# A change to a kernel

A Trainium2 kernel in Tile. Each change is traced through the code before it is run; then its result is given, and at the end why.

## The inputs

From the reference program:

~~~python
kernel_name = 'mk_prb_d2_jaxref_r8_9703f1'
~~~

The reference program's inputs, by name, type and shape:

~~~text
L0_attn_x: float32 [4, 256, 512]
L0_attn_Wq_d: float32 [512, 12]
L0_attn_bq_d: float32 [12]
L0_attn_W_qk: float32 [12, 128]
L0_attn_b_qk: float32 [128]
L0_attn_Wkv_d: float32 [512, 4]
L0_attn_bkv_d: float32 [4]
L0_attn_Wv_u: float32 [4, 512]
L0_attn_bv_u: float32 [512]
L0_attn_Wo: float32 [512, 512]
L0_attn_bo: float32 [512]
L0_ffn_W_gate: float16 [1792, 512]
L0_ffn_W_up: float16 [1792, 512]
L0_ffn_W_down: float16 [512, 1792]
L1_attn_in_proj_w: float32 [512, 2048]
L1_attn_conv_w: float32 [1024, 4]
L1_attn_conv_b: float32 [1024]
L1_attn_x_proj_w: float32 [64, 1024]
L1_attn_dt_proj_w: float32 [1024, 32]
L1_attn_dt_bias: float32 [1024]
L1_attn_A_log: float32 [1024, 16]
L1_attn_D_param: float32 [1024]
L1_attn_out_proj_w: float32 [512, 1024]
L1_attn_dt_ln_w: float32 [32]
L1_attn_B_ln_w: float32 [16]
L1_attn_C_ln_w: float32 [16]
L1_ffn_base_W: float32 [512, 512]
L1_ffn_router_W: float32 [8, 512]
L1_ffn_lora_A: float32 [8, 512, 16]
L1_ffn_lora_B: float32 [8, 16, 512]
~~~

## The kernel

This version passes the check below. Parts that the changes do not touch are left out, as marked.

~~~python
from contextlib import ExitStack
import concourse.bass as bass
import concourse.tile as tile
from concourse import mybir
from concourse._compat import with_exitstack
F16 = mybir.dt.float16
F32 = mybir.dt.float32
F32R = mybir.dt.float32r
AF = mybir.ActivationFunctionType
ALU = mybir.AluOpType
AX = mybir.AxisListType
PSUM = bass.MemoryType.PSUM
DRAM = bass.MemoryType.DRAM
P = 128
B, S, D = 4, 256, 512
T = B * S
NTB = T // P
HC = D // P
NH, KVL, QL = 32, 4, 12
M = 1792
MC = M // P
DIN, NST, KC, RK = 1024, 16, 4, 32
DC = DIN // P
NE, LR = 8, 16
NG = 4
NB = P // NG
LN_EPS = 1e-5
RMS_EPS = 1e-6
C_ID, C_REP, C_MK, C_MQ, C_REV, C_BLK, C_END = 0, 128, 256, 260, 264, 280, 344
V_CW, V_CB, V_DB, V_AL, V_D, V_END = 0, 4, 5, 6, 22, 23
# ... lines 31 to 55 left out
):
    nc = tc.nc
    mm = nc.tensor.matmul
    ctx.enter_context(tc.manual_schedule())
    keep = ctx.enter_context(tc.tile_pool(name="keep", bufs=1))
    x = keep.tile([P, NTB, D], F32, name="x")
    cst = keep.tile([P, C_END], F32, name="cst")
    def load_block(tb, eng):
        eng.dma_start(x[:, tb, :], x_d[tb * P : (tb + 1) * P, :])
    load_block(0, nc.scalar)
# ... lines 66 to 71 left out
    eps = keep.tile([P, 3], F32, name="eps")
# ... lines 73 to 76 left out
    psmm = ctx.enter_context(tc.tile_pool(name="psmm", bufs=3, space=PSUM))
    ps0 = ExitStack()
    pssc = ps0.enter_context(tc.tile_pool(name="pssc", bufs=2, space=PSUM))
    psav = ps0.enter_context(tc.tile_pool(name="psav", bufs=1, space=PSUM))
    pre = ctx.enter_context(tc.tile_pool(name="pre", bufs=1, side="right"))
    att = ExitStack()
    ap1 = att.enter_context(tc.tile_pool(name="att", bufs=1, side="right"))
    wlat = ap1.tile([P, HC, 40], F32, name="wlat")
    nc.sync.dma_start(wlat[:, :, 0:32], wlat_d[:, :, 0:32])
    nc.sync.dma_start(wlat[:, :, 32:40], wlat_d[:, :, QL : QL + 8])
    wqk = ap1.tile([QL, 1 + 2 * P], F32, name="wqk")
    nc.sync.dma_start(wqk, wqk_d)
    blat = ap1.tile([P, 3], F32, name="blat")
    nc.sync.dma_start(blat, blat_d)
    mat = l0.enter_context(tc.tile_pool(name="mat", bufs=1))
    m_att = mat.tile([P, 2, D], F32, name="m_att")
    live = {}
    fold = ExitStack()
    make = fold.enter_context(tc.tile_pool(name="fold", bufs=1))
    bo = mat.tile([1, D + P], F32, name="bo")
    idh = ident.rearrange("p (g h r) -> p g h r", g=4, h=4)
    zq = make.tile([P, 4, 4 + P], F32, name="zq")
    nc.gpsimd.memset(zq, 0.0)
    zs = make.tile([40, 4, P], F32, name="zs")
    nc.gpsimd.memset(zs, 0.0)
    zz = make.tile([40, S], F32, name="zz")
    nc.gpsimd.memset(zz, 0.0)
    selq = ap1.tile([P, 4, 4 + P], F32R, name="selq")
    selk = ap1.tile([40, 4, P], F32R, name="selk")
    ks = ap1.tile([40, S], F32R, name="ks")
    mask = ap1.tile([P, 8], F32, name="mask")
    zk = ap1.tile([P, NTB, 56], F32, name="zk")
    nc.gpsimd.memset(zk, 0.0)
    mpl2 = []
    for i in range(2):
        t = ap1.tile([P, 2, 4, 32], F32, name=f"mpl{i}")
# ... lines 113 to 133 left out
    def masks():
        nc.vector.tensor_reduce(
            mask, ident.rearrange("p (h r) -> p r h", h=4)[:, 16:24, :], AX.X, ALU.add
        )
        nc.vector.tensor_scalar_mul(mask, mask, -1.0)
    def fold_load():
        live["wvt"] = ffn.tile([P, 4, P], F32, tag="g", name="wvt", bufs=2)
        nc.sync.dma_start(live["wvt"], wvt_d)
        live["wo"] = ap1.tile([P, 4, D], F32, tag="pe", name="wo", bufs=2)
        nc.sync.dma_start(live["wo"], wo_d)
        nc.sync.dma_start(bo, bo_d)
    def fold_att(hf):
        wvt, wo = live["wvt"], live["wo"]
        pm = psmm.tile([P, D], F32, tag="mm", name="pm")
        for c in range(2):
            mm(pm, lhsT=wvt[:, 2 * hf + c, :], rhs=wo[:, 2 * hf + c, :],
               start=(c == 0), stop=(c == 1 and hf == 1))
        if hf == 0:
            mm(pm, lhsT=bo[:, D : D + P], rhs=bo[:, 0:D], start=False, stop=True)
        nc.scalar.copy(m_att[:, hf, :], pm)
    tok = {}
    def ln_begin(th):
        tok[th] = (
            ap1.tile([P, HC, 512], F32, tag="pe", name="xnT", bufs=2),
            tuple(ffn.tile([P, HC, 512], F32R, tag=f"x{n}", name=f"x{n}") for n in ("hi", "lo")),
            ap1.tile([P, 4, 2], F32, tag="ln_mv", name="mv"),
            ap1.tile([P, 4], F32, tag="ln_rs", name="rs"),
        )
    def ln_stats(th, i):
        mv = tok[th][2]
        st = ap1.tile([P, 6], F32, tag="ln_st", name="st", bufs=2)
        nc.vector.bn_stats(st, x[:, 4 * th + i, :])
        nc.vector.bn_aggr(mv[:, i, :], st)
    def ln_root(th, i, n):
        mv, rs = tok[th][2:]
        nc.scalar.activation(rs[:, i : i + n], mv[:, i : i + n, 1], AF.Sqrt, bias=eps[:, 0:1])
    def ln_scale(th, i, n):
        mv, rs = tok[th][2:]
        nc.vector.reciprocal(rs[:, i : i + n], rs[:, i : i + n])
        for k in range(i, i + n):
            xn = ap1.tile([P, D], F32, tag="ln_xn", name="xn", bufs=2)
            nc.vector.tensor_scalar(
                xn, x[:, 4 * th + k, :], mv[:, k, 0:1], rs[:, k : k + 1], ALU.subtract, ALU.mult
            )
            tok[th, k] = xn
    def ln_turn(th, i):
        xnT, (hi, lo) = tok[th][:2]
        pt = psmm.tile([P, HC, P], F32, tag="mm", name="pt")
        for hc in range(HC):
            nc.tensor.transpose(pt[:, hc, :], tok[th, i][:, hc * P : (hc + 1) * P], ident)
        w = slice(i * P, (i + 1) * P)
        nc.scalar.copy(hi[:, :, w], pt)
        nc.scalar.copy(xnT[:, :, w], pt)
        tok[th, i] = pt
    def ln_rest(th, i):
        hi, lo = tok[th][1]
        w = slice(i * P, (i + 1) * P)
        nc.vector.tensor_tensor(lo[:, :, w], tok[th, i], hi[:, :, w].bitcast(F32), ALU.subtract)
    xns, first_ln = {}, {}
    def pre_stats(i):
        if i == 0:
            first_ln["mv"] = ap1.tile([P, 4, 2], F32, tag="ln_mv", name="mv")
            first_ln["rs"] = ap1.tile([P, 4], F32, tag="ln_rs", name="rs")
        st = ap1.tile([P, 6], F32, tag="ln_st", name="st", bufs=2)
        nc.vector.bn_stats(st, x[:, i, :])
        nc.vector.bn_aggr(first_ln["mv"][:, i, :], st)
    def pre_scale():
        mv, rs = first_ln["mv"], first_ln["rs"]
        nc.scalar.activation(rs[:, 0:2], mv[:, 0:2, 1], AF.Sqrt, bias=eps[:, 0:1])
        nc.scalar.preload_act_table_set("exp_and_others")
        nc.vector.reciprocal(rs[:, 0:2], rs[:, 0:2])
        for i in range(2):
            first_ln[i] = ap1.tile([P, D], F32, tag="ln_xn", name="xn", bufs=2)
            nc.vector.tensor_scalar(
                first_ln[i], x[:, i, :], mv[:, i, 0:1], rs[:, i : i + 1], ALU.subtract, ALU.mult
            )
    def pre_turn(i):
        if i == 0:
            xns[0] = pre.tile([P, HC, S], F32, tag="xn1T", name="xn1T")
        pt = psmm.tile([P, HC, P], F32, tag="mm", name="pt")
        for hc in range(HC):
            nc.tensor.transpose(pt[:, hc, :], first_ln[i][:, hc * P : (hc + 1) * P], ident)
        nc.vector.tensor_copy(xns[0][:, :, i * P : (i + 1) * P], pt)
    qs, kms = {}, {}
    def latents(b):
        xnT = tok[b // 2][0][:, :, b % 2 * S : (b % 2 + 1) * S]
        pl = psmm.tile([P, 2, S], F32, tag="mm", name="pl")
        for hc in range(HC):
            mm(pl[:40, 0, :], lhsT=wlat[:, hc, :], rhs=xnT[:, hc, :],
               start=(hc == 0), stop=(hc == HC - 1))
        kT = ap1.tile([8, S], F32, tag="kT", name="kT")
# ... lines 225 to 227 left out
        cq = ap1.tile([P, 512], F32, tag="rd", name="cq")[:QL, 0:S]
# ... lines 229 to 231 left out
        km = ap1.tile([P, 4, S], F32R, tag="km", name="km", bufs=2)
        for h in range(2):
            p = psmm.tile([P, 2, S], F32, tag="mm", name="pkm")
# ... lines 235 to 239 left out
        pq = psmm.tile([P, 2, S], F32, tag="mm", name="pq")
        q8 = ap1.tile([P, 2, S], F32, tag="q8", name="q8")
# ... lines 242 to 249 left out
        part = [ap1.tile([P, 2, S], F32R, tag=f"q{n}", name=f"q{n}") for n in ("hi", "lo")]
        nc.scalar.copy(part[0], q8)
        nc.vector.tensor_tensor(part[1], q8, part[0].bitcast(F32), ALU.subtract)
        yield
        pz = psmm.tile([P, 2, 8], F32, tag="mm", name="pz")
# ... lines 255 to 258 left out
        qg = ap1.tile([P, 4, 2, S], F32R, tag="qg", name="qg", bufs=2)
        qs[b] = qg
        for gq in range(4):
            p = psmm.tile([P, 2, S], F32, tag="mm", name="pqg")
            for hf in range(2):
                for k in range(2):
                    mm(p[:, hf, :], lhsT=selq[:, gq, 4 - 4 * k : 4 - 4 * k + P],
                       rhs=part[k][:, hf, :], start=(k == 0), stop=(k == 1))
            (nc.scalar.copy if gq % 2 else nc.vector.tensor_copy)(qg[:, gq], p)
            yield
    def scores_max(b, j):
        gq, hf, qb = j // 4, j // 2 % 2, j % 2
        sc = pssc.tile([P, 2, 512], F32, tag="sc", name="sc")
        for hp in range(2):
            mm(sc[:, hp, :], lhsT=qs[b][:, gq, hf, qb * P : (qb + 1) * P],
               rhs=kms[b][:, 2 * hp : 2 * hp + 2, :], start=True, stop=True)
        nc.vector.tensor_reduce(
            mpl2[b % 2][:, qb, :, 16 + 2 * gq + hf].rearrange("p (a i) -> p a i", a=2),
            sc.rearrange("p a (i k) -> p a i k", i=2), AX.X, ALU.max,
        )
    def put_max(b):
        pm = psmm.tile([P, S], F32, tag="mm", name="pmT")
# ... lines 281 to 285 left out
        for gq in range(4):
            for hf in range(2):
                g = 2 * gq + hf
                q = qs[b][:, gq, hf, :]
                nc.vector.scalar_tensor_tensor(
                    q, pm, mask[:, g : g + 1], q.bitcast(F32), ALU.mult, ALU.add
                )
    avs, pes = {}, {}
    def attend(b, k, t):
        c, h4 = k // 4, k % 4
        if t == 0:
            pes[b, k] = ap1.tile([P, 4, 512], F32, tag="pe", name="pe", bufs=2)
        sc = pssc.tile([P, 2, 512], F32, tag="sc", name="scT")
        for j in range(2):
            mm(sc[:, j, :], lhsT=kms[b][:, h4, c * P : (c + 1) * P], rhs=qs[b][:, 2 * t + j],
               start=True, stop=True)
        nc.scalar.activation(pes[b, k][:, 2 * t : 2 * t + 2, :], sc, AF.Exp)
    def weigh(b, k):
        c, h4 = k // 4, k % 4
        if k == 0:
            avs[b] = psav.tile([P, 2, S], F32, tag="av", name="av")
        for gq in range(4):
            mm(avs[b][32 * gq : 32 * gq + 32].rearrange("p a b -> p (a b)"),
               lhsT=zk[:, 2 * b + c, 24 - 8 * h4 : 56 - 8 * h4], rhs=pes[b, k][:, gq, :],
               start=(c == 0 and h4 == 0), stop=(c == 1 and h4 == 3))
    def normalize(b, ff):
        o8 = ap1.tile([P, 2, S], F32, tag="q8", name="o8")
        nc.scalar.copy(o8, avs[b])
        go(ff, 3)
        pd = psmm.tile([P, 2, S], F32, tag="mm", name="pden")
        mm(pd.rearrange("p a b -> p (a b)"), lhsT=rep, rhs=o8.rearrange("p a b -> p (a b)"),
           start=True, stop=True)
        rd = ap1.tile([P, 2, S], F32, tag="rd", name="rd")
        for i in range(2):
            w = slice(i * P, (i + 1) * P)
            nc.vector.reciprocal(rd[:, :, w], pd[:, :, w])
            nc.vector.tensor_tensor(
                o8ns[b // 2][:, :, b % 2 * S + i * P : b % 2 * S + (i + 1) * P],
# ... lines 324 to 328 left out
    NW = 2 * MC
    def load_w(i):
        if i < 2 * NW:
            t = ffn.tile([P, HC, P], F32R, tag="wgu", name="wgu", bufs=4)
            nc.gpsimd.dma_start(t, wgu_d[i % NW // 2, :, i % 2])
            wgus[i] = t
    def gate_up(th):
        hi, lo = hids[th]
        xs = tok[th][1]
        for m in range(MC):
            for k in range(2):
                i = th * NW + 2 * m + k
                load_w(i + 3)
                if th == 0 and k == 0 and m % 2 == 1:
                    nc.gpsimd.dma_start(wd[:, m - 1 : m + 1, :], wd_d[:, m - 1 : m + 1, :])
                ps = psmm.tile([P, 512], F32, tag="mm", name="pg" if k == 0 else "pu")
                for hc in range(HC):
# ... lines 346 to 350 left out
                if k == 0:
                    g = ffn.tile([P, 512], F32, tag="g", name="g", bufs=2)
                    nc.scalar.activation(g, ps, AF.Tanh, scale=0.5)
                    nc.vector.scalar_tensor_tensor(g, g, 1.0, ps, ALU.add, ALU.mult)
                else:
                    nc.vector.scalar_tensor_tensor(g, g, 0.5, ps, ALU.mult, ALU.mult)
                    nc.scalar.copy(hi[:, m, :], g)
                    nc.gpsimd.tensor_tensor(lo[:, m, :], g, hi[:, m, :].bitcast(F32), ALU.subtract)
                yield
    def down(th, i):
        tb = 4 * th + i
        po = psmm.tile([P, D], F32, tag="mm", name="po")
        for hf in range(2):
            mm(po, lhsT=o8ns[th][:, hf, i * P : (i + 1) * P], rhs=m_att[:, hf, :],
               start=(hf == 0), stop=False)
        yield
        for m in range(MC):
            for j in range(2):
                mm(po, lhsT=hids[th][j][:, m, i * P : (i + 1) * P], rhs=wd[:, m, :],
                   start=False, stop=(m == MC - 1 and j == 1))
            if m < MC - 1 or th:
                yield
        if tb < 6:
            nc.vector.tensor_tensor(x[:, tb, :], x[:, tb, :], po, ALU.add)
        else:
            live["last", tb] = po
        yield
    def add_last(tb):
        nc.vector.tensor_tensor(x[:, tb, :], x[:, tb, :], live.pop(("last", tb)), ALU.add)
    def go(gen, n=1000):
        for _ in range(n):
            if next(gen, 1) == 1:
                break
    def hidden(th):
        o8ns[th] = hid.tile([P, 2, 512], F32, tag="o8n", name="o8n")
        hids[th] = tuple(
            hid.tile([P, MC, 512], F32R, tag=f"h{n}", name=f"h{n}") for n in ("hi", "lo")
        )
    def attention(b, ff, after, first, step, side=()):
# ... lines 390 to 411 left out
    ffn = att.enter_context(tc.tile_pool(name="ffn", bufs=1, side="right"))
# ... lines 413 to 431 left out
    fold_load()
    for tb in range(4, NTB):
        load_block(tb, nc.sync)
    hid = l0.enter_context(tc.tile_pool(name="hid", bufs=1))
    wd = hid.tile([P, MC, D], F32R, name="wd")
    hidden(0)
    ff = gate_up(0)
# ... lines 439 to 443 left out
    for j in range(16):
        scores_max(0, j)
        if j in (4, 8):
            fold_att(j // 8)
            go(ff, 1)
        else:
            go(ff, 2 if j % 3 else 1)
        if j % 2 == 1:
            go(second, 1)
    go(second)
    attention(0, ff, True, 8, 4)
    attention(1, ff, False, 8, 2, [(ln_begin, 1)] + [(ln_stats, 1, i) for i in range(4)]
              + [(ln_root, 1, 0, 4), (ln_scale, 1, 0, 2)])
    go(ff)
    ff = (0 for i in range(4) for _ in down(0, i))
# ... lines 459 to 478 left out
    ff = gate_up(1)
    attention(2, ff, True, 10, 4)
    attention(3, ff, False, 10, 4, [(pre_stats, 0), (pre_stats, 1), (pre_scale,), (pre_turn, 0),
                                    (pre_turn, 1)])
# ... lines 483 to 485 left out
    w1 = ctx.enter_context(tc.tile_pool(name="w1", bufs=1, side="right"))
    psx = ctx.enter_context(tc.tile_pool(name="psx", bufs=1, space=PSUM))
    psy = ctx.enter_context(tc.tile_pool(name="psy", bufs=1, space=PSUM))
    psb = ctx.enter_context(tc.tile_pool(name="psb", bufs=1, space=PSUM))
    scr = ctx.enter_context(tc.tile_pool(name="scr", bufs=4, space=DRAM))
    HALF = DC // 2
    NP = DC // 2
    NU = NST // NG
    PER = DC * NU
    xcs, nrms, dts, szs, crows = {}, {}, {}, {}, {}
    def weights(d, c0):
        t = w1.tile([P, 2, HC, P], F32, tag="w_in", name="w_in", bufs=3)
        nc.sync.dma_start(t, d[:, c0 : c0 + 2])
        return t
    w_of = {}
    t = w_of["x", 0, 0] = w1.tile([P, 2, HC, P], F32, tag="w_in", name="w_in", bufs=3)
    for i in range(2):
        nc.sync.dma_start(t[:, i], inx_d[:, i])
    vec = w1.tile([P, DC, V_END], F32, name="vec")
# ... lines 505 to 507 left out
    al = w1.tile([P, NG, DC, NST], F32, tag="u", name="al")
    xpw = w1.tile([P, DC, 64], F32, name="xpw")
    lnw = w1.tile([64, 1], F32, name="lnw")
    dtw = w1.tile([RK, DIN], F32, name="dtw")
    def load_rest():
        for n in range(NG):
            for k in range(NG):
                nc.sync.dma_start(
                    al[n * NB : (n + 1) * NB, k],
                    vec_d[k * NB : (k + 1) * NB, :, V_AL : V_AL + NST],
                )
        nc.sync.dma_start(xpw, xp_d)
        nc.sync.dma_start(lnw, lnw_d)
        nc.sync.dma_start(dtw, dtw_d)
    aneg = w1.tile([P, DC, NG, NU], F32, name="aneg")
    stack = w1.tile([P, NB], F32, name="stack")
    bcsel = w1.tile([64, 2, NU, P], F32, name="bcsel")
# ... lines 525 to 529 left out
    dgs = w1.tile([P, DC, P], F32, name="dgs")
    pads = []
    for i in range(2):
        t = w1.tile([P, 2, KC - 1 + S], F32, name=f"pad{i}")
# ... lines 534 to 536 left out
    def decay_tile(pool):
        t = pool.tile([P, NG, S], F32, name=f"decay{len(decay)}")
        nc.gpsimd.memset(t[:, :, 0:1], 0.0)
        decay.append(t)
    decay_tile(w1)
    ysum = psy.tile([P, S], F32, name="ysum")
    brow = [psb.tile([P, 2, S], F32, name=f"brow{i}") for i in range(2)]
    def odd(b):
        return act if b % 2 else w1
    def exp_set():
        nc.scalar.preload_act_table_set("natural_log_exp_and_others")
    def inv_root(out, v, e):
        nc.scalar.activation(out, v, AF.Ln, bias=e)
        nc.scalar.activation(out, out, AF.Exp, scale=-0.5)
    def norm_stats(b):
        mv = w1.tile([P, 2, 2], F32, tag="mv1", name="mv1", bufs=2)
        for i in range(2):
            st = w1.tile([P, 6], F32, tag="st1", name="st1", bufs=2)
            nc.vector.bn_stats(st, x[:, 2 * b + i, :])
            nc.vector.bn_aggr(mv[:, i, :], st)
        rs = w1.tile([P, 2], F32, tag="rsn", name="rsn", bufs=2)
        inv_root(rs, mv[:, :, 1], eps[:, 0:1])
        live["ln", b] = mv, rs
    def norm_scale(b):
        mv, rs = live["ln", b]
        sh = w1.tile([P, 2], F32, tag="sh1", name="sh1", bufs=2)
        nc.vector.scalar_tensor_tensor(sh, mv[:, :, 0], -1.0, rs, ALU.mult, ALU.mult)
        out = []
        for i in range(2):
            t = w1.tile([P, D], F32, tag="xnt", name="xnt", bufs=2)
            nc.scalar.activation(t, x[:, 2 * b + i, :], AF.Identity, bias=sh[:, i : i + 1],
                                 scale=rs[:, i : i + 1])
            out.append(t)
        live["xnt", b] = out
    def norm_turn(b, i):
        pt = psmm.tile([P, HC, P], F32, tag="mm", name="pt")
        for hc in range(HC):
            nc.tensor.transpose(pt[:, hc, :], live["xnt", b][i][:, hc * P : (hc + 1) * P], ident)
        live["pt", b, i] = pt
    act, late_w = None, {}
    def norm_copy(b, i):
        if i == 0:
            xns[b] = (act if b % 2 else pre).tile([P, HC, S], F32, tag="xn1T", name="xn1T")
        nc.scalar.copy(xns[b][:, :, i * P : (i + 1) * P], live["pt", b, i])
    def px_mm(b, p, i):
        if i == 0:
            live["px", b, p] = psmm.tile([P, 2, S], F32, tag="mm", name="px")
        w, px = w_of["x", b, p], live["px", b, p]
        for hc in range(HC):
            mm(px[:, i, :], lhsT=w[:, i, hc, :], rhs=xns[b][:, hc, :],
               start=(hc == 0), stop=(hc == HC - 1))
    def conv_in(b, p):
        px = live["px", b, p]
        if p == 0:
            xcs[b] = (act if b % 3 else w1).tile([P, DC, S], F32, tag=f"xc{b % 3}", name="xc")
        nc.scalar.copy(pads[p % 2][:, :, KC - 1 :], px)
        for i in range(2):
            v = vec[:, 2 * p + i, :]
            nc.scalar.activation(xcs[b][:, 2 * p + 1, :] if i else px[:, 0, :], px[:, i, :],
                                 AF.Identity, bias=v[:, V_CB : V_CB + 1],
                                 scale=v[:, V_CW + KC - 1 : V_CW + KC])
        tp = w1.tile([P, KC - 1, S], F32, tag="tap", name="tap")
        for k in range(KC - 1):
            nc.scalar.activation(tp[:, k, :], pads[p % 2][:, 1, k : k + S], AF.Identity,
                                 scale=vec[:, 2 * p + 1, V_CW + k : V_CW + k + 1])
        live["tap"] = tp
    def conv_taps(b, p):
        px, c = live["px", b, p], 2 * p
        for k in range(KC - 1):
            nc.vector.scalar_tensor_tensor(
                px[:, 0, :] if k < KC - 2 else xcs[b][:, c, :], pads[p % 2][:, 0, k : k + S],
                vec[:, c, V_CW + k : V_CW + k + 1], px[:, 0, :], ALU.mult, ALU.add,
            )
        xc = xcs[b][:, c + 1, :]
        for k in range(KC - 1):
            nc.gpsimd.tensor_tensor(xc, xc, live["tap"][:, k, :], ALU.add)
    def conv_silu(b, z=None):
        nc.scalar.activation(xcs[b], xcs[b], AF.Silu)
        if z is not None:
            gate_silu(*z)
        else:
            exp_set()
    def pp_mm(b, h):
        if h == 0:
            live["pp"] = psmm.tile([P, 2, S], F32, tag="mm", name="pp")
        for c in range(h * HALF, (h + 1) * HALF):
            mm(live["pp"][:64, 0, :], lhsT=xpw[:, c, :], rhs=xcs[b][:, c, :],
               start=(c == 0), stop=(c == DC - 1))
    def pp_square(b):
        pp = live["pp"]
        sq = w1.tile([64, S], F32, tag="sq", name="sq")
        nc.scalar.activation(sq, pp[:64, 0, :], AF.Square)
        mm(pp[:64, 1, :], lhsT=cst[:64, C_BLK : C_BLK + 64], rhs=sq, start=True, stop=True)
        live["rs"] = w1.tile([64, S], F32, tag="sq", name="rs1")
        inv_root(live["rs"], pp[:64, 1, :], eps[:64, 1:2])
    def pp_norm(b):
        rs = live["rs"]
        nrms[b] = w1.tile([64, S], F32, tag="nrm", name="nrm")
        nc.vector.scalar_tensor_tensor(
            nrms[b], live["pp"][:64, 0, :], lnw[:, 0:1], rs, ALU.mult, ALU.mult
        )
    def b_rows(b, i):
        for g in (2 * i, 2 * i + 1):
            mm(brow[i][:, g % 2, :], lhsT=bcsel[:, 0, g, :], rhs=nrms[b], start=True, stop=True)
    def c_rows(b, i):
        pc = psmm.tile([P, 2, S], F32, tag="mm", name="pcr")
        for j in range(2):
            mm(pc[:, j, :], lhsT=bcsel[:, 1, 2 * i + j, :], rhs=nrms[b], start=True, stop=True)
        if i == 0:
            crows[b] = odd(b).tile([P, NU, S], F32, tag="cr", name="cr")
        nc.scalar.copy(crows[b][:, 2 * i : 2 * i + 2, :], pc)
    def step_in(b, h, q, part=(0, 1)):
        if q == 0 and part[0] == 0:
            dts[b, h] = odd(h).tile([P, HALF, S], F32, tag="dt", name="dt")
            live["u"] = w1.tile([P, HALF, S], F32, tag="u", name="u")
        pd = psmm.tile([P, 2, S], F32, tag="mm", name="pdt")
        for i in part:
            c = h * HALF + 2 * q + i
            mm(pd[:, i, :], lhsT=dtw[:, c * P : (c + 1) * P], rhs=nrms[b][0:RK, :],
               start=True, stop=True)
        for i in part:
            j = 2 * q + i
            db = vec[:, h * HALF + j, V_DB : V_DB + 1]
            nc.scalar.activation(live["u"][:, j, :], pd[:, i, :], AF.Abs, bias=db)
            nc.scalar.activation(dts[b, h][:, j, :], pd[:, i, :], AF.Relu, bias=db)
    def step_exp(b, h, q=slice(0, 4)):
        if q.start == 0:
            live["lw"] = w1.tile([P, HALF, S], F32, tag="lw", name="lw")
            live["e"] = w1.tile([P, HALF, S], F32, tag="e", name="e")
        u, w, e = (live[n][:, q, :] for n in ("u", "lw", "e"))
        nc.scalar.activation(u, u, AF.Exp, scale=-1.0)
        nc.scalar.activation(w, u, AF.Identity, bias=1.0)
        nc.scalar.activation(e, w, AF.Identity, bias=eps[:, 2:3])
        nc.scalar.activation(w, w, AF.Ln)
    def step_out(b, h, q, k):
        s = slice(2 * q, 2 * q + 2)
        e, dt = live["e"][:, s, :], dts[b, h][:, s, :]
        if k == 0:
            nc.gpsimd.tensor_tensor(e, live["u"][:, s, :], e, ALU.subtract)
        elif k == 1:
            nc.gpsimd.tensor_tensor(e, e, live["lw"][:, s, :], ALU.add)
        else:
            nc.gpsimd.tensor_tensor(dt, dt, e, ALU.add)
            send("dt", b, 2 * h + q, dt)
    def step_x(b, p):
        du = w1.tile([P, 2, S], F32, tag="xnt", name="du", bufs=2)
        q = 2 * (p % (NP // 2))
        nc.gpsimd.tensor_tensor(
            du, dts[b, p // (NP // 2)][:, q : q + 2, :], xcs[b][:, 2 * p : 2 * p + 2, :], ALU.mult
        )
        send("du", b, p, du)
    def send(n, b, p, t):
        live[n, b, p] = scr.tile([2, P, S], F32, tag=n, name=f"{n}d")
        nc.sync.dma_start(live[n, b, p].rearrange("c p t -> p c t"), t)
    def spread(n, b, c):
        t = w1.tile([P, NG, S], F32, tag=f"{n}s", name=f"{n}s", bufs=2)
        src = live[n, b, c // 2][c % 2].rearrange("(k j) t -> j k t", k=NG)
        for i in range(NG):
            nc.sync.dma_start(t[i * NB : (i + 1) * NB], src)
        live[n + "s", b, c] = t
    def pz_mm(b, p, i):
        if i == 0:
            live["pz", b, p] = psmm.tile([P, 2, S], F32, tag="mm", name="pz1")
        w, pz = w_of["z", b, p], live["pz", b, p]
        for hc in range(HC):
            mm(pz[:, i, :], lhsT=w[:, i, hc, :], rhs=xns[b][:, hc, :],
               start=(hc == 0), stop=(hc == HC - 1))
    def gate_silu(b, *ps):
        for p in ps:
            szs[b, p] = act.tile([P, 2, S], F32, tag="sz", name="sz", bufs=3)
            nc.scalar.activation(szs[b, p], live["pz", b, p], AF.Silu)
        exp_set()
    lent = {
        "d": ("d", "w_in", "d", "w_in"), "h": ("w_in", "u", "w_in", "u"),
        "hc": ("w_in", "lw", "e", "lw"),
    }
    def lend(n, u):
        tag = lent[n][u]
        return w1.tile([P, NG, S], F32, tag=tag, name=n, bufs=3 if tag == "w_in" else 1)
    def decays(u):
        b, c, g = u // PER, u % PER // NU, u % NU
        if u >= len(lent["d"]):
            da = decay[u % len(decay)]
        elif lent["d"][u] == "d":
            da = decay[0]
        else:
            da = lend("d", u)
            nc.gpsimd.memset(da[:, :, 0:1], 0.0)
        live["da", u] = da
        for k in range(NG):
            nc.scalar.activation(da[:, k, 1:], live["dts", b, c][:, k, 1:], AF.Exp,
                                 scale=aneg[:, c, k, g : g + 1])
    def scan_in(u):
        b, c, g = u // PER, u % PER // NU, u % NU
        bx = psx.tile([P, NG, S], F32, tag="bx", name="bx")
        nc.vector.tensor_tensor(
            bx, brow[g // 2][:, g % 2, :].unsqueeze(1).to_broadcast([P, NG, S]), live["dus", b, c], ALU.mult
        )
        live["bx"] = bx
    def scan(u, parts=1):
        b, c, g = u // PER, u % PER // NU, u % NU
        da, bx = live.pop(("da", u)), live["bx"]
        if u < len(lent["h"]):
            h, hc = lend("h", u), lend("hc", u)
        else:
            h = act.tile([P, NG, S], F32, tag="h", name="h", bufs=2)
            hc = act.tile([P, NG, S], F32, tag="hc", name="hc", bufs=3)
        for k in range(parts):
            n = slice(k * NG // parts, (k + 1) * NG // parts)
            nc.vector.tensor_tensor_scan(
                h[:, n].rearrange("p n t -> p (n t)"), da[:, n].rearrange("p n t -> p (n t)"),
                bx[:, n].rearrange("p n t -> p (n t)"), 0.0, ALU.mult, ALU.add,
            )
            nc.gpsimd.tensor_tensor(
                hc[:, n], h[:, n],
                crows[b][:, g, :].unsqueeze(1).to_broadcast([P, NG // parts, S]), ALU.mult,
            )
        live["hc", u] = hc
    def states_sum(u):
        b, c, g = u // PER, u % PER // NU, u % NU
        hc = live.pop(("hc", u))
        if g == 0:
            mm(ysum, lhsT=dgs[:, c, :], rhs=xcs[b][:, c, :], start=True, stop=False)
        for k in range(NG):
            mm(ysum[k * NB : (k + 1) * NB, :], lhsT=stack, rhs=hc[:, k, :],
               start=False, stop=(g == NU - 1))
    def close_chunk(b, c):
        nc.vector.tensor_tensor(
            xcs[b][:, c, :], ysum, szs[b, c // 2][:, c % 2, :], ALU.mult
        )
    def router(b, i):
        if i == 0:
            live["ml"] = act.tile([P, NR, NE + P], F32, tag="ml", name="ml")
        pr = psmm.tile([P, NE + P], F32, tag="mm", name="pr")
        for hc in range(HC):
            mm(pr, lhsT=xns[b + i // 2][:, hc, i % 2 * P : (i % 2 + 1) * P], rhs=late_w["rl"][:, hc, :],
               start=(hc == 0), stop=(hc == HC - 1))
        nc.scalar.copy(live["ml"][:, i, :], pr)
    NR = 4
    m1 = w1.tile([P, NR], F32, name="m1")
    b2 = w1.tile([P, NR], F32, name="b2")
    ex = w1.tile([P, NR, NE], F32, name="ex")
    sel2 = w1.tile([P, NR, NE], F32, name="sel2")
    rev = cst[:, C_REV : C_REV + NE].unsqueeze(1).to_broadcast([P, NR, NE])
    def over(v):
        return v.unsqueeze(2).to_broadcast([P, NR, NE])
    def first_of(out, tmp, val, top):
        nc.vector.tensor_reduce(top, val, AX.X, ALU.max)
        nc.vector.tensor_tensor(tmp, val, over(top), ALU.is_equal)
        nc.vector.tensor_tensor(tmp, tmp, rev, ALU.mult)
        nc.vector.tensor_reduce(m1, tmp, AX.X, ALU.max)
        nc.vector.tensor_tensor(out, tmp, over(m1), ALU.is_equal)
    def route_exp(b):
        lg = live["ml"][:, :, 0:NE]
        nc.vector.tensor_reduce(m1, lg, AX.X, ALU.max)
        nc.vector.tensor_tensor(ex, lg, over(m1), ALU.subtract)
        nc.scalar.activation(ex, ex, AF.Exp)
    def route(b):
        w = psx.tile([P, NG, S], F32, tag="bx", name="w")
# ... lines 796 to 799 left out
        first_of(sel, sel, ex, m2)
        nc.vector.scalar_tensor_tensor(best, sel, -4.0, ex, ALU.mult, ALU.add)
        first_of(sel2, tmp, best, b2)
        nc.vector.tensor_tensor(sel, sel, sel2, ALU.add)
        nc.vector.tensor_tensor(sel, sel, ex, ALU.mult)
        nc.vector.tensor_tensor(m2, m2, b2, ALU.add)
        nc.vector.reciprocal(b2, m2)
        nc.vector.scalar_tensor_tensor(sel, sel, 2.0, over(b2), ALU.mult, ALU.mult)
        for n in range(2):
            mid = act.tile([P, 2, NE, LR], F32, tag="mid", name="mid", bufs=2)
# ... lines 810 to 815 left out
    def expert_turn(b):
        pt = psmm.tile([P, S], F32, tag="mm", name="pt1")
        for i in range(2):
            nc.tensor.transpose(
                pt[:, i * P : (i + 1) * P], live["mid", b][:, i].rearrange("p e r -> p (e r)"), ident
            )
        live["mt"] = act.tile([P, S], F32, tag="mt", name="mt")
        nc.scalar.copy(live["mt"], pt)
    def dense(b, i, k):
        if k == 0:
            live["po", b, i] = psmm.tile([P, D], F32, tag="mm", name="po1")
        for hc in (2 * k, 2 * k + 1):
            mm(live["po", b, i], lhsT=xns[b][:, hc, i * P : (i + 1) * P], rhs=late_w["bw"][:, hc, :],
               start=(hc == 0), stop=False)
    def expert_out(b, i):
        mm(live["po", b, i], lhsT=ident, rhs=x[:, 2 * b + i, :], start=False, stop=False)
        mm(live["po", b, i], lhsT=live["mt"][:, i * P : (i + 1) * P], rhs=late_w["lb"],
           start=False, stop=False)
    def out_mm(b, i, c):
        mm(live["po", b, i], lhsT=xcs[b][:, c, i * P : (i + 1) * P], rhs=late_w["ow"][:, c, :],
           start=False, stop=(c == DC - 1))
    def out_x(b, i):
        tb = 2 * b + i
        nc.scalar.copy(x[:, tb, :], live.pop(("po", b, i)))
        nc.sync.dma_start(out_d[tb * P : (tb + 1) * P, :], x[:, tb, :])
    def load_x(b, p):
        w_of["x", b, p] = weights(inx_d, 2 * p)
    def load_z(b, p):
        w_of["z", b, p] = weights(inz_d, 2 * p)
    exp_set()
    ff = (0 for i in range(4) for _ in down(1, i))
    go(ff, 9)
    for c in range(DC):
        nc.gpsimd.tensor_scalar(
            dgs[:, c, :], ident, vec[:, c, V_D : V_D + 1], 1.0, ALU.mult, ALU.mult
        )
    for p in range(NP):
# ... lines 853 to 861 left out
    px = live["px", 0, 3]
    nc.scalar.copy(pads[1][:, :, KC - 1 :], px)
    for i in range(2):
        v = vec[:, 6 + i, :]
        nc.scalar.activation(px[:, i, :], px[:, i, :], AF.Identity, bias=v[:, V_CB : V_CB + 1],
                             scale=v[:, V_CW + KC - 1 : V_CW + KC])
    for i in range(2):
        for k in range(KC - 1):
            nc.vector.scalar_tensor_tensor(
                px[:, i, :] if k < KC - 2 else xcs[0][:, 6 + i, :], pads[1][:, i, k : k + S],
                vec[:, 6 + i, V_CW + k : V_CW + k + 1], px[:, i, :], ALU.mult, ALU.add,
            )
    nc.scalar.activation(xcs[0][:, 0:6, :], xcs[0][:, 0:6, :], AF.Silu)
    nc.scalar.activation(xcs[0][:, 6:8, :], xcs[0][:, 6:8, :], AF.Silu)
    exp_set()
    sel = w1.tile([P, KC - 1, S], F32, tag="tap", name="sel").rearrange("p k t -> p (k t)")
# ... lines 878 to 881 left out
    for n in range(NG):
        w = slice(n * NB, (n + 1) * NB)
        nc.scalar.activation(
            aneg[w], al[w].rearrange("p k c (g n) -> p c k g n", n=NG)[:, :, :, :, n], AF.Exp
        )
    nc.gpsimd.tensor_scalar(aneg, aneg, -1.0, 1.0, ALU.mult, ALU.mult)
    go(ff, 8)
    pp_mm(0, 0)
# ... lines 890 to 893 left out
    for j in range(2):
        step_in(0, 0, 0, (j,))
        step_exp(0, 0, slice(j, j + 1))
    b_rows(0, 0)
    c_rows(0, 0)
    u, e, lw = live["u"], live["e"], live["lw"]
    dt = dts[0, 0]
    du = w1.tile([P, 2, S], F32, tag="xnt", name="du", bufs=2)
    for j, eng in ((0, nc.vector), (1, nc.gpsimd)):
        eng.tensor_tensor(e[:, j, :], u[:, j, :], e[:, j, :], ALU.subtract)
        eng.tensor_tensor(e[:, j, :], e[:, j, :], lw[:, j, :], ALU.add)
        eng.tensor_tensor(dt[:, j, :], dt[:, j, :], e[:, j, :], ALU.add)
        eng.tensor_tensor(du[:, j, :], dt[:, j, :], xcs[0][:, j, :], ALU.mult)
    go(ff, 9)
    pdts = psx.tile([P, NG, S], F32, tag="bx", name="pdts")
    for k in range(NG):
        mm(pdts[:, k, :], lhsT=sel[:, k * P : (k + 1) * P], rhs=dt[:, 0, :], start=True, stop=True)
    live["dts", 0, 0] = w1.tile([P, NG, S], F32, tag="dts", name="dts", bufs=2)
    live["dus", 0, 0] = w1.tile([P, NG, S], F32, tag="dus", name="dus", bufs=2)
    nc.vector.tensor_copy(live["dts", 0, 0], pdts)
    for i in range(2):
        pdu = psmm.tile([P, 2, S], F32, tag="mm", name="pdus")
        for k in range(2):
            mm(pdu[:, k, :], lhsT=sel[:, (2 * i + k) * P : (2 * i + k + 1) * P], rhs=du[:, 0, :],
               start=True, stop=True)
        nc.vector.tensor_copy(live["dus", 0, 0][:, 2 * i : 2 * i + 2, :], pdu)
    for n, t in (("dt", dt[:, 1, :]), ("du", du[:, 1, :])):
        live[n, 0, 0] = scr.tile([2, P, S], F32, tag=n, name=f"{n}d")
        nc.sync.dma_start(live[n, 0, 0][1], t)
    decays(0)
    scan_in(0)
    spread("dt", 0, 1)
    spread("du", 0, 1)
    b_rows(0, 1)
    c_rows(0, 1)
    decays(1)
    step_in(0, 0, 1)
    step_exp(0, 0, slice(2, 4))
    def open_act():
        nonlocal act
        l0.close()
        act = ctx.enter_context(tc.tile_pool(name="act", bufs=1))
        decay_tile(act)
        decay_tile(act)
        for n, shape, d in (("rl", [P, HC, NE + P], rl_d), ("bw", [P, HC, D], base_d),
                            ("lb", [P, D], lb_d), ("ow", [P, DC, D], ow_d)):
            late_w[n] = act.tile(shape, F32, name=n)
            nc.sync.dma_start(late_w[n], d)
    at, late_at = {}, {}
    def put(b, s, f, *a):
        at.setdefault(b * PER + s, []).append((f, a))
    def put_late(b, s, f, *a):
        late_at.setdefault(b * PER + s, []).append((f, a))
    for b in range(B):
        nxt = b + 1
        if b:
            put(b, 0, b_rows, b, 1)
            put(b, 0, spread, "du", b, 1)
            for c in range(DC):
                put(b, c // 2, out_mm, b - 1, 1, c)
            put(b, 3, out_x, b - 1, 1)
            put(b, 4, dense, b - 1, 0, 0)
            put(b, 5, dense, b - 1, 0, 1)
            put(b, 5, expert_out, b - 1, 0)
            for c in range(DC):
                put(b, 6 + c, out_mm, b - 1, 0, c)
            put(b, 15, out_x, b - 1, 0)
        else:
            for k in range(3):
                put(b, k, step_out, b, 0, 1, k)
            put(b, 2, step_x, b, 1)
            put(b, 1, load_z, b, 0)
            put(b, 4, load_z, b, 1)
            for p, u in ((0, 2), (1, 6)):
                for i in range(2):
                    put(b, u, pz_mm, b, p, i)
            put(b, 2, go, ff)
            put(b, 4, gate_silu, b, 0)
            put(b, 8, gate_silu, b, 1)
            put_late(b, 2, add_last, 6)
            put_late(b, 3, add_last, 7)
        if b:
            put(b, 0, gate_silu, b, 0, 1)
        o = 0 if b else 3
        put(b, 1 if b else 5, step_in, b, 1, 0)
        put(b, 2 if b else 6, step_in, b, 1, 1)
        put(b, 3 if b else 7, step_exp, b, 1)
        for q in range(2):
            for k in range(3):
                put(b, 5 + o + 3 * q + k, step_out, b, 1, q, k)
        for p in (2, 3):
            put(b, 3 * p + 2 + o, step_x, b, p)
        for c in range(2, DC):
            o = 0 if b or c < 4 else 1
            put(b, 4 * c - 6 + o, spread, "dt", b, c)
            put(b, 4 * c - 4 + o, spread, "du", b, c)
        put(b, 10, load_z, b, 2)
        put(b, 12, load_z, b, 3)
        for p, at_i, at_g in ((2, (14, 15), 16), (3, (19, 21), 23)):
            for i in range(2):
                put(b, at_i[i], pz_mm, b, p, i)
            if p == 3 or nxt == B:
                put(b, at_g, gate_silu, b, p)
        if nxt < B:
            o = 0 if b else 1
            put(b, 0 if b else 2, norm_stats, nxt)
            put(b, 2 + o, norm_scale, nxt)
            put(b, 3 + o, norm_turn, nxt, 0)
            put(b, 4 + o, norm_copy, nxt, 0)
            put(b, 4 + o, norm_turn, nxt, 1)
            put(b, 5 + o, norm_copy, nxt, 1)
            for p in range(NP):
                put(b, 2 * p if b else (5, 6, 7, 8)[p], load_x, nxt, p)
                for i in range(2):
                    put(b, 6 + o + 2 * p + i, px_mm, nxt, p, i)
                put(b, 8 + o + 2 * p, conv_in, nxt, p)
                put(b, 9 + o + 2 * p, conv_taps, nxt, p)
            put(b, 16 + o, conv_silu, nxt, (b, 2))
            put(b, 17 + o, pp_mm, nxt, 0)
            put(b, 18, pp_mm, nxt, 1)
            put(b, 19, pp_square, nxt)
            put_late(b, 20, pp_norm, nxt)
            put(b, 21, step_in, nxt, 0, 0)
            put(b, 22, step_in, nxt, 0, 1)
            put(b, 22, c_rows, nxt, 0)
            put(b, 23, step_exp, nxt, 0)
            put(b, 23, c_rows, nxt, 1)
            for q in range(2):
                for k in range(3):
                    put(b, 24 + 3 * q + k, step_out, nxt, 0, q, k)
            put(b, 27, step_x, nxt, 0)
            put(b, 27, spread, "dt", nxt, 0)
            put(b, 29, spread, "du", nxt, 0)
            put(b, 30, step_x, nxt, 1)
            put(b, 30, b_rows, nxt, 0)
            put(b, 31, spread, "dt", nxt, 1)
            put(b, 23, load_z, nxt, 0)
            put(b, 25, load_z, nxt, 1)
            for k, u in enumerate((27, 28, 29, 31)):
                put(b, u, pz_mm, nxt, k // 2, k % 2)
            if b % 2 == 0:
                for i, u in enumerate((16, 17, 18, 20)):
                    put(b, u, router, b, i)
                put(b, 22, route_exp, b)
# ... lines 1038 to 1041 left out
            put(b, 27, expert_out, b, 1)
        else:
            put(b, 12, expert_turn, b)
            put(b, 17, dense, b, 0, 0)
            put(b, 18, dense, b, 0, 1)
            put(b, 18, expert_out, b, 0)
            put(b, 20, dense, b, 1, 0)
            put(b, 21, dense, b, 1, 1)
            put(b, 21, expert_out, b, 1)
    total = B * PER
    late = []
    for u in range(total + 2):
        if u < 2:
            go(ff, 12)
        if 3 <= u < total - 2:
            decays(u + 2)
        for f, a in at.get(u, ()):
            f(*a)
        if u < total:
            if u:
                scan_in(u)
        last = u - 2
        if last >= 0 and last % NU == NU - 1:
            c = last % PER // NU
            close_chunk(last // PER, c)
            if last // PER == B - 1:
                late.append(c)
        if u < total:
            scan(u, 1 if u < total - 1 else 4)
            if u == 2:
                open_act()
            if u < 3:
                decays(u + 2)
        for f, a in late_at.get(u, ()):
            f(*a)
        if late and u >= total - PER + 22:
            c = late.pop(0)
            for i in range(2):
                out_mm(B - 1, i, c)
        if 1 <= u <= total:
            states_sum(u - 1)
    for i in range(2):
        for c in late:
            out_mm(B - 1, i, c)
        out_x(B - 1, i)
def _layout(i):
    import numpy as np
    def f32(shape):
        return np.zeros(shape, np.float32)
    def chunked(w, n=P):
        return w.reshape(-1, n, w.shape[1]).transpose(1, 0, 2)
    row = np.arange(P)
    hh, r, h4 = row // 8, row % 8, (row // 8) % 4
# ... lines 1095 to 1100 left out
    cst[:, C_REV : C_REV + 2 * NE] = np.tile(np.arange(NE, 0, -1), 2)[None, :]
    for a, z in ((0, RK), (RK, RK + NST), (RK + NST, RK + 2 * NST)):
        cst[a:z, C_BLK + a : C_BLK + z] = 1.0 / (z - a)
    wlat = f32((D, QL + P))
# ... lines 1105 to 1126 left out
    wgu = wgu.reshape(2, MC, P, HC, P).transpose(1, 4, 0, 3, 2)
    w_in = i["L1_attn_in_proj_w"].reshape(HC, P, 2, DC, P).transpose(2, 1, 3, 0, 4)
    vec = np.concatenate(
        [i["L1_attn_conv_w"], i["L1_attn_conv_b"][:, None], i["L1_attn_dt_bias"][:, None],
         i["L1_attn_A_log"], i["L1_attn_D_param"][:, None]], axis=1,
    )
    lora_a = i["L1_ffn_lora_A"].transpose(1, 0, 2).reshape(D, NE * LR)
    return {
# ... lines 1135 to 1143 left out
        "wd": chunked(i["L0_ffn_W_down"].T),
        "inx": w_in[0],
        "inz": w_in[1],
        "vec": chunked(vec),
        "xp": chunked(i["L1_attn_x_proj_w"].T),
        "dtw": i["L1_attn_dt_proj_w"].T,
        "lnw": np.concatenate(
            [i["L1_attn_dt_ln_w"], i["L1_attn_B_ln_w"], i["L1_attn_C_ln_w"]]
        )[:, None],
        "ow": chunked(i["L1_attn_out_proj_w"].T),
        "base": chunked(i["L1_ffn_base_W"].T),
        "rl": chunked(np.concatenate([i["L1_ffn_router_W"].T, lora_a], axis=1)),
        "lb": i["L1_ffn_lora_B"].reshape(NE * LR, D),
    }
def kernel(**inputs):
# ... lines 1159 to 1164 left out
    for name, a in laid.items():
        a = np.ascontiguousarray(a)
        arrays[f"in_{name}"] = a
        args.append(
            nc.dram_tensor(f"in_{name}", a.shape, mybir.dt.from_np(a.dtype), kind="ExternalInput").ap()
        )
    args.append(nc.dram_tensor("out_0", (T, D), F32, kind="ExternalOutput").ap())
# ... lines 1172 to 1176 left out
~~~

## The check

Each version is built for the chip and then run in the instruction-level simulator with its race detector on. The run must end, and the outputs must be finite and agree with the reference within bounds. A version can fail by a data race, a semaphore race, a deadlock, NaN or inf, wrong values, a read of memory that it has not written, or a refusal by the build. The simulator fills memory that was never written with NaN and refuses most reads of bytes that still belong to an earlier tile. Tile gives a tile its slot at its first write; tiles of one tag take their slots in the order in which the code first writes them, while other ready work may be reordered; a deadlock over slots is found when the kernel is built.

## Change 1, to the kernel above

~~~diff
--- before.py
+++ after.py
@@ -370,7 +370,7 @@
                    start=False, stop=(m == MC - 1 and j == 1))
             if m < MC - 1 or th:
                 yield
-        if tb < 6:
+        if tb < 5:
             nc.vector.tensor_tensor(x[:, tb, :], x[:, tb, :], po, ALU.add)
         else:
             live["last", tb] = po
@@ -668,6 +668,24 @@
         nc.scalar.activation(w, u, AF.Identity, bias=1.0)
         nc.scalar.activation(e, w, AF.Identity, bias=eps[:, 2:3])
         nc.scalar.activation(w, w, AF.Ln)
+    def one_step(c):
+        pd = psmm.tile([P, 2, S], F32, tag="mm", name="pdt")[:, 0, :]
+        mm(pd, lhsT=dtw[:, c * P : (c + 1) * P], rhs=nrms[0][0:RK, :], start=True, stop=True)
+        t = live["one"] = w1.tile([P, KC - 1, S], F32, tag="tap", name="one")
+        u, w, e = (t[:, k, :] for k in range(3))
+        db = vec[:, c, V_DB : V_DB + 1]
+        nc.scalar.activation(u, pd, AF.Abs, bias=db)
+        nc.scalar.activation(dts[0, 0][:, c, :], pd, AF.Relu, bias=db)
+        nc.scalar.activation(u, u, AF.Exp, scale=-1.0)
+        nc.scalar.activation(w, u, AF.Identity, bias=1.0)
+        nc.scalar.activation(e, w, AF.Identity, bias=eps[:, 2:3])
+        nc.scalar.activation(w, w, AF.Ln)
+    def one_out(c):
+        u, w, e = (live["one"][:, k, :] for k in range(3))
+        dt = dts[0, 0][:, c, :]
+        nc.gpsimd.tensor_tensor(e, u, e, ALU.subtract)
+        nc.gpsimd.tensor_tensor(e, e, w, ALU.add)
+        nc.gpsimd.tensor_tensor(dt, dt, e, ALU.add)
     def step_out(b, h, q, k):
         s = slice(2 * q, 2 * q + 2)
         e, dt = live["e"][:, s, :], dts[b, h][:, s, :]
@@ -707,8 +725,8 @@
             nc.scalar.activation(szs[b, p], live["pz", b, p], AF.Silu)
         exp_set()
     lent = {
-        "d": ("d", "w_in", "d", "w_in"), "h": ("w_in", "u", "w_in", "u"),
-        "hc": ("w_in", "lw", "e", "lw"),
+        "d": ("d", "w_in", "d", "w_in"), "h": ("w_in", "u", "e", "u"),
+        "hc": ("w_in", "lw", "w_in", "lw"),
     }
     def lend(n, u):
         tag = lent[n][u]
@@ -904,7 +922,7 @@
         eng.tensor_tensor(e[:, j, :], e[:, j, :], lw[:, j, :], ALU.add)
         eng.tensor_tensor(dt[:, j, :], dt[:, j, :], e[:, j, :], ALU.add)
         eng.tensor_tensor(du[:, j, :], dt[:, j, :], xcs[0][:, j, :], ALU.mult)
-    go(ff, 9)
+    go(ff, 5)
     pdts = psx.tile([P, NG, S], F32, tag="bx", name="pdts")
     for k in range(NG):
         mm(pdts[:, k, :], lhsT=sel[:, k * P : (k + 1) * P], rhs=dt[:, 0, :], start=True, stop=True)
@@ -927,8 +945,7 @@
     b_rows(0, 1)
     c_rows(0, 1)
     decays(1)
-    step_in(0, 0, 1)
-    step_exp(0, 0, slice(2, 4))
+    one_step(2)
     def open_act():
         nonlocal act
         l0.close()
@@ -937,8 +954,11 @@
         decay_tile(act)
         for n, shape, d in (("rl", [P, HC, NE + P], rl_d), ("bw", [P, HC, D], base_d),
                             ("lb", [P, D], lb_d), ("ow", [P, DC, D], ow_d)):
-            late_w[n] = act.tile(shape, F32, name=n)
-            nc.sync.dma_start(late_w[n], d)
+            late_w[n] = act.tile(shape, F32, name=n), d
+    def load_late(n):
+        t, d = late_w[n]
+        nc.sync.dma_start(t, d)
+        late_w[n] = t
     at, late_at = {}, {}
     def put(b, s, f, *a):
         at.setdefault(b * PER + s, []).append((f, a))
@@ -959,19 +979,23 @@
                 put(b, 6 + c, out_mm, b - 1, 0, c)
             put(b, 15, out_x, b - 1, 0)
         else:
-            for k in range(3):
-                put(b, k, step_out, b, 0, 1, k)
+            put(b, 1, one_out, 2)
+            put(b, 1, one_step, 3)
+            put(b, 2, one_out, 3)
+            put(b, 2, lambda: send("dt", 0, 1, dts[0, 0][:, 2:4, :]))
             put(b, 2, step_x, b, 1)
-            put(b, 1, load_z, b, 0)
+            put_late(b, 2, load_z, b, 0)
             put(b, 4, load_z, b, 1)
-            for p, u in ((0, 2), (1, 6)):
+            for k, n in enumerate(("rl", "bw", "lb", "ow")):
+                put(b, 9 + 2 * k, load_late, n)
+            for p, u in ((0, 3), (1, 6)):
                 for i in range(2):
                     put(b, u, pz_mm, b, p, i)
-            put(b, 2, go, ff)
             put(b, 4, gate_silu, b, 0)
             put(b, 8, gate_silu, b, 1)
-            put_late(b, 2, add_last, 6)
-            put_late(b, 3, add_last, 7)
+            put_late(b, 1, add_last, 5)
+            put_late(b, 3, add_last, 6)
+            put_late(b, 4, add_last, 7)
         if b:
             put(b, 0, gate_silu, b, 0, 1)
         o = 0 if b else 3
@@ -996,12 +1020,15 @@
                 put(b, at_g, gate_silu, b, p)
         if nxt < B:
             o = 0 if b else 1
-            put(b, 0 if b else 2, norm_stats, nxt)
-            put(b, 2 + o, norm_scale, nxt)
-            put(b, 3 + o, norm_turn, nxt, 0)
-            put(b, 4 + o, norm_copy, nxt, 0)
-            put(b, 4 + o, norm_turn, nxt, 1)
-            put(b, 5 + o, norm_copy, nxt, 1)
+            if b:
+                put(b, 0, norm_stats, nxt)
+            else:
+                put_late(b, 3, norm_stats, nxt)
+            put(b, 2 if b else 4, norm_scale, nxt)
+            put(b, 3 if b else 5, norm_turn, nxt, 0)
+            (put if b else put_late)(b, 4 if b else 5, norm_copy, nxt, 0)
+            put(b, 4 if b else 5, norm_turn, nxt, 1)
+            (put if b else put_late)(b, 5, norm_copy, nxt, 1)
             for p in range(NP):
                 put(b, 2 * p if b else (5, 6, 7, 8)[p], load_x, nxt, p)
                 for i in range(2):
@@ -1051,8 +1078,6 @@
     total = B * PER
     late = []
     for u in range(total + 2):
-        if u < 2:
-            go(ff, 12)
         if 3 <= u < total - 2:
             decays(u + 2)
         for f, a in at.get(u, ()):
@@ -1068,9 +1093,7 @@
                 late.append(c)
         if u < total:
             scan(u, 1 if u < total - 1 else 4)
-            if u == 2:
-                open_act()
-            if u < 3:
+            if u < 2:
                 decays(u + 2)
         for f, a in late_at.get(u, ()):
             f(*a)
@@ -1080,6 +1103,11 @@
                 out_mm(B - 1, i, c)
         if 1 <= u <= total:
             states_sum(u - 1)
+        if u < 3:
+            go(ff, (9, 12, 100)[u])
+        if u == 2:
+            open_act()
+            decays(4)
     for i in range(2):
         for c in late:
             out_mm(B - 1, i, c)
~~~

### Trace

1. The diff in order:
- `down`: `if tb < 5` makes token block 5 deferred like 6 and 7. Its `po` (psmm tag "mm", bufs=3) stays held until `add_last(5)`.
- `one_step`/`one_out`: per-chunk step for chunks 2 and 3, on one "mm" tile and one "tap" tile, writing `dts[0, 0]`.
- `lent`: h(2) goes "w_in" to "e", and hc(2) goes "e" to "w_in".
- `go(ff, 9)` becomes 5, and `step_in`/`step_exp` for rows 2 and 3 become `one_step(2)`.
- `open_act` stores `(tile, d)`. `load_late` issues the DMAs at steps 9, 11, 13 and 15.
- Schedule, b=0: `one_out(2)`, `one_step(3)` at 1; `one_out(3)`, send, `step_x` at 2; `load_z(0,0)` late 2; its `pz_mm` at 3; `add_last` 5/6/7 at late 1/3/4.
- Norm work for b=1: stats late 3, scale 4, turns 5, copies late 5.
- Loop: `go(ff, (9, 12, 100)[u])` at the end of u, then `open_act` and `decays(4)` at the end of u=2.

2. `down` yields. For th=1 each call yields once, then 14 times, then once after the add or store: 16. Four calls give 64. `live["last", 5]` is set on trip 32. Printed trips before late 1 are 9+8+5+9 = 31, plus L from the omitted lines 853-861 and 890-893. `add_last(5)` needs L >= 1, otherwise its pop has no key. L is unseen; lines 853-861 are the body of the `for p in range(NP)` loop. No failure can be drawn from the printed lines, but this is a residual risk.

3. Can the three "mm" slots deadlock? Before the loop, at 22+L trips, po5 is probably open, and `one_step(2)` needs one slot, released by its Relu read. At u=1, `one_step(3)` meets po5 and perhaps po6, and takes the third slot. Three held `po` tiles there would need 31+L >= 49, so L >= 18. With such an L the earlier schedule (26+L+12+12) would have finished all 64 trips before its `go(ff)` at u=2, which makes that reading unlikely. Late 1 frees po5. `go(ff,12)` and `go(ff,100)` bring po6 and po7, two held.

4. At u=3 `pz` takes the third slot. Late 3 frees po6, `gate_silu(0,0)` at 4 reads and frees `pz`, and late 4 frees po7. At u=5 `step_in(0,1,0)` takes `pdt`, and the two `norm_turn` calls take `pt` twice: three slots at most, with no release waiting on a later write. At u=6 `pt` tiles are gone through the late 5 copies; `pz(0,1)` and `pdt` fit. At 7 `px` joins `pz`, and at 8 `gate_silu(0,1)` frees `pz`. No cycle.

5. Tag "w_in", bufs=3. `decays(1)` takes A, and scan(0) takes B for h and C for hc. At u=1, `decays(3)` takes D: B is free after scan(0)'s gpsimd multiply. After scan(1), A is free; after `states_sum(0)` at the end of u=1, C is free. At u=2, hc(2) takes E in one of them and late 2 `load_z(0,0)` takes F in the other. Would F wait on E, whose reader `states_sum(2)` sits behind `pz_mm` on TensorE at u=3? No: they occupy different slots. `load_z(0,1)` at 4 can use D's slot, freed by scan(3). `load_x` at 5, 6, 7, 8 finds slots from F, E and, at 7, from `load_z(0,1)` whose `pz_mm` ran at 6. Closed.

6. Tags "u", "lw", "e", bufs=1. The prologue rows 0 and 1 are consumed before the loop. h(1)="u" and hc(1)="lw" follow. h(2)="e" frees at scan(2)'s multiply; h(3)="u" and hc(3)="lw" follow the scan(1) multiply and `states_sum(1)` at u=2. `step_in(0,1,0)` at 5 and `step_exp` at 7 come afterwards. Rows 2 and 3 of the old `u`, `lw`, `e` are no longer written; are they read? The prologue's loop uses only j=0,1, and `step_out(0,0,1,k)` is removed. No.

7. Tag "tap", bufs=1. `sel` is last printed in the `pdu` matmuls, before `one_step(2)`. At step 1 the list runs `one_out(2)` first, then `one_step(3)`, so `live["one"]` is read before it is replaced. `one_out(3)` is at 2; `conv_in` takes the tag again at 9. Shape [P,3,256] supplies u, w, e, each written before `one_out`. GpSimd operands are all SBUF; the PSUM reads are ScalarE's, which is legal.

8. Data for chunks 2 and 3. `dts[0,0]` has HALF=4 rows, so c=2 and 3 are in range. At u=2 the list order is `one_out(3)`, the lambda send of rows 2:4, `step_x(0,1)`, then `spread("dt",0,2)` appended further down. `live["dt",0,1]` exists first. The spread reuses the "dts" buffer of chunk 0, last read by `decays(3)` at u=1. `nrms[0]` stays until `pp_norm` late 20.

9. `act` before it exists? New uses: `szs` at 4, `odd(1)` at 5, `norm_copy` b=1 at late 5; h and hc from `act` begin at u=4. `open_act` is at the end of u=2, and `decays(4)` needs `decay[1]`, created immediately before. `l0.close()` follows `go(ff,100)`, so every `wd` and `hids` reader is already written. The dependency tracking covers the reused bytes.

10. Late weights. `rl` is loaded at 9 and `router` starts at 16; `lb` at 13 and `ow` at 15 precede `expert_out` at 27 and `out_mm` of b=1. `bw` at 11 is read by `dense`, whose b=0 puts may be in omitted lines 1038-1041; printed late uses are after 11. `late_w[n]` becomes the tile before those reads.

11. Norm chain: stats late 3, scale 4, both turns at 5, copies in order at late 5 with i=0 creating `xns[1]`; first `px_mm` is 7. The adds to x rows 5, 6 and 7 land by late 4, while the printed norm reads for b=1 touch rows 2 and 3, and rows 4 to 7 only serve b=2 and 3.

12. Weighing: no printed line gives a fault. The riskiest new hold is po5/po6/po7 against three "mm" slots, closed by `put_late(b, 1, add_last, 5)` before the `go` that reaches po7. The unseen trip count L is the remaining doubt. The forecast is a pass.

Verdict before the run: it passes the check (chance of passing: 82 in 100).

### Result

The version passed the check.

## Why change 1 passed

A near version deadlocked:

~~~text
DeadlockException: Deadlock detected!
Tile pdt_2840 (needed by I-2841, InstMatmult from kernel.py::655) is waiting for a slot of tag 'mm' of pool 'psmm' (bufs=3); all of that tag's slots are held by pt_2803, pt_2808, pz1_2831.
Tile w_in_2911 (needed by I-2912, InstDMACopy from kernel.py::498) is waiting for a slot of tag 'w_in' (without tag= or offset=, a tile's tag is its name) of pool 'w1' (bufs=3); all of that tag's slots are held by w_in_2813, w_in_2855, w_in_2882.
If the tiles on a line above must be live at the same time, raise bufs= for their tag or give some of them another tag.
  line 1200, in kernel: with tile.TileContext(nc) as tc:
~~~

From that version to this one:

~~~diff
--- before.py
+++ after.py
@@ -1027,7 +1027,7 @@
             put(b, 2 if b else 4, norm_scale, nxt)
             put(b, 3 if b else 5, norm_turn, nxt, 0)
-            put(b, 4 if b else 6, norm_copy, nxt, 0)
+            (put if b else put_late)(b, 4 if b else 5, norm_copy, nxt, 0)
             put(b, 4 if b else 5, norm_turn, nxt, 1)
-            put(b, 5 + o, norm_copy, nxt, 1)
+            (put if b else put_late)(b, 5, norm_copy, nxt, 1)
             for p in range(NP):
                 put(b, 2 * p if b else (5, 6, 7, 8)[p], load_x, nxt, p)
~~~

The tight spot is the three slots of tag "mm" at steps 5 and 6. At step 5, `step_in(0, 1, 0)` takes and releases a `pdt`, then both `norm_turn` calls leave two `pt` tiles held. At step 6 the list runs `pz_mm(0, 1, ...)`, whose `pz1` is held until `gate_silu` at 8, then `step_in(0, 1, 1)`, which needs a `pdt`.

`(put if b else put_late)(b, 4 if b else 5, norm_copy, nxt, 0)` and its companion place both ScalarE reads of the `pt` tiles at the end of step 5, so only `pz1` is held when `pdt` is written.

In the near version both copies fell at step 6 (`6`, and `5 + o` with `o` = 1). Their puts come after that of `step_in`, so they stand behind its Abs and Relu on ScalarE. Those wait for `pdt`, and `pdt` waits for a `pt`. The message names this: `pdt_2840` waits while `pt_2803`, `pt_2808` and `pz1_2831` hold "mm". The "w_in" line is likely a consequence: the fourth `load_x` needs the first one's slot, and its `px_mm` needs the blocked copies.

The rule, that a slot returns only after its tile's last use, here a read, comes from the message and the code's order. The earlier kernel had its turns at 4 and 5, so only one `pt` met `pz1` and `pdt`.

On a chip. No chip run of this version is shown, and a pass in the simulator leaves that open.

The trace in hindsight. The forecast was right. Step 4 decided it: "`pt` tiles are gone through the late 5 copies", with `pz` and `pdt` fitting at step 6. Recounted: 64 trips, 31 printed before late 1, and L >= 18 for three held `po` tiles.

Step 5 is incomplete: it names three sources for four `load_x` calls. The one at 8 reuses the first one's slot, freed by `px_mm(1, 0, 1)` at 8.

Step 12 ranks the `po` tiles as riskiest, but the near run broke at the two `pt` tiles plus `pz1`, which step 4 had closed.

Steps 2 and 3 rested on the left-out trip count L. The pass settles that L is at least 1 and that no slot cycle arises there.

To carry over. When PSUM evacuations are rescheduled in a kernel with hand-kept order, list for each step which tiles of the three-slot tag are held, and, where all three slots are held, check that a releasing copy stands before, on its own engine, any instruction that waits for a further tile of that tag.
